# A change to a kernel

A Trainium2 kernel in raw Bass. Each change is traced through the code before it is run; then its result is given, and at the end why.

## The inputs

The reference program's inputs, by name, type and shape:

~~~text
x: float32 [4, 512, 128]
ctx_1024: float32 [4, 77, 128]
mask_1x1xSxS2_ik1: int32 [1, 1, 512, 77]
mask_BxS2_bf1: bool [4, 77]
L0_attn_W_charge: float32 [1, 128]
L0_attn_b_charge: float32 [1]
L0_attn_W_shell: float32 [64, 128]
L0_attn_b_shell: float32 [64]
L0_attn_omega: float32 [32, 64]
L0_attn_rff_bias: float32 [32]
L0_attn_W_combine: float32 [64, 320]
L0_attn_W_v: float32 [128, 128]
L0_attn_b_v: float32 [128]
L0_attn_W_out: float32 [128, 128]
L0_attn_b_out: float32 [128]
L0_attn_log_temp: float32 []
L0_xattn_w_q: float32 [128, 128]
L0_xattn_w_k: float32 [128, 128]
L0_xattn_w_v: float32 [128, 128]
L0_xattn_w_o: float32 [128, 128]
L0_ffn_W_r: float32 [128, 128]
L0_ffn_W_k: float32 [128, 128]
L0_ffn_W_v: float32 [128, 128]
L0_ffn_mu_r: float32 [128]
L0_ffn_mu_k: float32 [128]
L1_attn_w_qkv: float32 [384, 128]
L1_attn_w_proj: float32 [128, 128]
L1_attn_b_proj: float32 [128]
L1_xattn_W: float32 [128, 256]
L1_xattn_b: float32 [128]
L1_ffn_ln_g: float32 [128]
L1_ffn_ln_b: float32 [128]
L1_ffn_router_w: float32 [128, 8]
L1_ffn_up_W: float32 [8, 128, 512]
L1_ffn_up_b: float32 [8, 512]
L1_ffn_down_W: float32 [8, 512, 128]
L1_ffn_down_b: float32 [8, 128]
L1_ffn_spec0_W: float32 [2, 512, 512]
L1_ffn_spec0_b: float32 [2, 512]
L1_ffn_ln0_g: float32 [2, 512]
L1_ffn_ln0_b: float32 [2, 512]
L1_ffn_spec1a_W: float32 [2, 512, 256]
L1_ffn_spec1a_b: float32 [2, 256]
L1_ffn_spec1b_W: float32 [2, 256, 512]
L1_ffn_spec1b_b: float32 [2, 512]
L1_ffn_ln1_g: float32 [2, 512]
L1_ffn_ln1_b: float32 [2, 512]
L1_ffn_spec2_W: float32 [2, 512, 512]
L1_ffn_spec2_b: float32 [2, 512]
L2_attn_Wq: float32 [128, 128]
L2_attn_bq: float32 [128]
L2_attn_Wk: float32 [128, 128]
L2_attn_bk: float32 [128]
L2_attn_Wv: float32 [128, 128]
L2_attn_bv: float32 [128]
L2_attn_Wo: float32 [128, 128]
L2_attn_bo: float32 [128]
L2_xattn_g_x: float32 [128]
L2_xattn_b_x: float32 [128]
L2_xattn_g_l: float32 [128]
L2_xattn_b_l: float32 [128]
L2_xattn_w_q: float32 [128, 512]
L2_xattn_w_kv: float32 [128, 1024]
L2_xattn_w_out: float32 [512, 128]
L2_xattn_g_o: float32 [128]
L2_xattn_b_o: float32 [128]
L2_ffn_clip_x: float32 [1]
L2_ffn_clip_down: float32 [1]
L2_ffn_w_gate: float32 [352, 128]
L2_ffn_w_up: float32 [352, 128]
L2_ffn_w_down: float32 [128, 352]
L3_attn_w_qkv: float32 [384, 128]
L3_attn_w_proj: float32 [128, 128]
L3_xattn_Wq: float32 [128, 128]
L3_xattn_bq: float32 [128]
L3_xattn_Wk: float32 [128, 128]
L3_xattn_bk: float32 [128]
L3_xattn_Wv: float32 [128, 128]
L3_xattn_bv: float32 [128]
L3_xattn_Wo: float32 [128, 128]
L3_xattn_bo: float32 [128]
L3_ffn_router_w: float32 [8, 128]
L3_ffn_experts_bias: float32 [8]
L3_ffn_w1: float32 [8, 128, 256]
L3_ffn_w3: float32 [8, 128, 256]
L3_ffn_w2: float32 [8, 256, 128]
L3_ffn_sw1: float32 [1, 128, 256]
L3_ffn_sw3: float32 [1, 128, 256]
L3_ffn_sw2: float32 [1, 256, 128]
~~~

## The kernel

This version passes the check below. Parts that the changes do not touch are left out, as marked.

~~~python
from contextlib import ExitStack
import concourse.bass as bass
import numpy as np
from concourse import mybir
ALU = mybir.AluOpType
ACT = mybir.ActivationFunctionType
AX = mybir.AxisListType.X
F32 = mybir.dt.float32
BF16 = mybir.dt.bfloat16
I32 = mybir.dt.int32
U8 = mybir.dt.uint8
U32 = mybir.dt.uint32
P = 128
B, S, SC = 4, 512, 77
CP = 96
NT = S // P
# ... lines 17 to 20 left out
BT = B
NEG = -float(2 ** 100)
# ... lines 23 to 25 left out
class Count:
    def __init__(self, eng, sem):
        self.eng, self.sem, self.n = eng, sem, 0
# ... lines 29 to 31 left out
    def wait(self):
        self.eng.wait_ge(self.sem, self.n)
class Core:
    def __init__(self, nc, ctx):
        self.nc, self.ctx, self.used = nc, ctx, None
        self.PS = ctx.enter_context(nc.psum_tensor("PS", [P, 8, 512], F32))
        self.X = self.sb("X", [P, BT * NT, P])
# ... lines 39 to 46 left out
        self.causal_b = self.sb("causal_b", [P, P], BF16)[:, :]
        self.causalT_b = self.sb("causalT_b", [P, P], BF16)[:, :]
    def sb(self, name, shape, dt=F32):
        return self.ctx.enter_context(self.nc.sbuf_tensor(name, shape, dt))
    def xt(self, b):
        return self.XT[:, b, 1:S + 1]
    def stage(self, name, signals, body, also=()):
        nc = self.nc
        with ExitStack() as own:
            held = ExitStack()
            sems = [held.enter_context(nc.semaphore(f"{name}_{s}")) for s in signals + ["statted", "rooted", "xt_copied"]]
            *_, self.statted, self.rooted, self.copied = sems
            self.clear()
            outer, self.ctx = self.ctx, own
# ... lines 61 to 63 left out
            self.ctx = outer
# ... lines 65 to 81 left out
    def norm_half_stats(self, y, step, b, h):
        v = self.nc.vector
        if y is not None:
            step(v.tensor_tensor(self.R[:, b, h], y, self.X[:, b * NT + h.start:b * NT + h.stop, :], ALU.add))
# ... lines 86 to 95 left out
    def norm_half_apply(self, dve, normed, b, n, i):
# ... lines 97 to 100 left out
        for t in range(h.start, h.stop):
            v.tensor_scalar(self.X[:, b * NT + t, :], self.R[:, b, t, :], self.MV[:, b, t, 0:1], self.rstd[:, b, t:t + 1],
# ... lines 103 to 115 left out
    def norm_tensor(self, pe, normed, turned, b, n):
        for i, h in enumerate(HALVES):
            if n:
                pe.wait_ge(self.copied, 2 * n + i - 1)
            for t in range(h.start, h.stop):
                pe.wait_ge(normed, n * NT + t + 1)
                ins = self.nc.tensor.transpose(self.PS[:, 2 + i, t * P:(t + 1) * P], self.X[:, b * NT + t, :], self.ident)
# ... lines 123 to 128 left out
class Dispatch:
    TILES = B * S * 2 // P + 7
    def __init__(self, k, name, d, rows, placed):
# ... lines 132 to 142 left out
        self.expert_i = k.sb(name + "_expert_i", [P, T], I32)
# ... lines 144 to 146 left out
        self.place_i = k.sb(name + "_place_i", [P, 2 * N], I32)
        self.row_i = k.sb(name + "_row_i", [P, 2 * N], I32)
        self.tile_i = k.sb(name + "_tile_i", [P, 2 * N], I32)
# ... lines 150 to 157 left out
        self.to = k.sb(name + "_to", [P, T], U32)
# ... lines 159 to 163 left out
    def constants_vector(self, step):
        v = self.k.nc.vector
        step.eng.wait_ge(self.d["landed"], 16)
# ... lines 167 to 223 left out
    def spread_vector(self, step, tiled, spread):
# ... lines 225 to 228 left out
        step.eng.wait_ge(tiled, 1)
# ... lines 230 to 247 left out
    def list_vector(self, step, bank, known):
        v, T = self.k.nc.vector, self.TILES
        ids = bank[:, 0:T]
        step(v.tensor_scalar(self.shift[:, :], ids, float(B * S) + 0.5, -float(B * S), ALU.is_gt, ALU.mult))
# ... lines 252 to 263 left out
CAUSAL = (
    ('L', 0, 0, 0), ('L', 0, 0, 1), ('V', -1, 2, 1), ('A', 1, 0, 0), ('X', -1, 3), ('L', 0, 0, 2), ('A', 1, 1, 0), ('L', 0, 0, 3),
    ('A', 1, 2, 0), ('B', 0, 0, 0), ('F', -2), ('B', 0, 0, 1), ('A', 1, 2, 1), ('B', 0, 0, 2), ('A', 1, 3, 0), ('B', 0, 0, 3),
    ('B', 0, 1, 0), ('A', 1, 3, 1), ('X', 0, 0), ('P', 1), ('B', 0, 1, 1), ('B', 0, 1, 2), ('Q', 2, 1), ('V', -1, 3, 1), ('B', 0, 1, 3),
    ('B', 0, 2, 0), ('Q', 2, 0), ('B', 0, 2, 1), ('B', 0, 2, 2), ('K', 2, 0), ('V', 0, 0, 1), ('B', 0, 2, 3), ('X', 0, 1), ('B', 0, 3, 0),
    ('T', 1), ('X', 0, 2), ('K', 2, 1), ('B', 0, 3, 1), ('B', 0, 3, 2), ('V', 0, 1, 1), ('A', 2, 0, 1), ('B', 0, 3, 3), ('A', 2, 1, 1),
# ... lines 270 to 275 left out
FULL = (
    ('B', 0, 0, 0), ('B', 0, 0, 1), ('V', -1, 2, 2), ('B', 0, 0, 2), ('A', 1, 0, 0), ('B', 0, 0, 3), ('Q', 2, 0), ('B', 0, 1, 0),
    ('A', 1, 1, 1), ('B', 0, 1, 1), ('Q', 2, 1), ('A', 1, 2, 1), ('B', 0, 1, 2), ('B', 0, 1, 3), ('K', 2, 0), ('A', 1, 3, 0),
    ('B', 0, 2, 0), ('B', 0, 2, 1), ('A', 1, 3, 1), ('K', 2, 1), ('B', 0, 2, 2), ('P', 1), ('V', 0, 0, 2), ('A', 2, 0, 1), ('B', 0, 2, 3),
    ('B', 0, 3, 0), ('F', -2), ('T', 1), ('B', 0, 3, 1), ('B', 0, 3, 2), ('A', 2, 1, 0), ('B', 0, 3, 3), ('A', 2, 2, 0),
# ... lines 281 to 286 left out
def attention16(k, name, w, cross=None, mask=None, causal=False):
# ... lines 288 to 305 left out
    def projections(b):
        return [("J", b, i) for i in range(4 if causal else 3)] if b < BT else []
# ... lines 308 to 341 left out
    for m in range(NG if crossed else 0):
# ... lines 343 to 345 left out
        base += [("B", m, 0, 0)] + nxt[:1] + [("B", m, 0, 1)]
        base += [("T", m + 1)] if m + 1 < NG else []
        base += [("V", m - 1, 0, 1)] if m else []
        base += [("B", m, 0, 2)] + nxt[1:] + [("B", m, 0, 3)]
# ... lines 350 to 352 left out
    else:
        group, batch = (CAUSAL, CAUSAL_BATCH) if causal else (FULL, FULL_BATCH)
# ... lines 355 to 380 left out
    last_b = lambda m: ub["B", m, len(KT) - 1, HG - 1]
# ... lines 382 to 386 left out
    clips = {u[1:]: i + 1 for i, u in enumerate([u for u in order if u[0] == "X"])}
    home = lambda m, kt: HG * ((m * ROUND + kt) % sets)
    def body(block, projected, high_made, rest_made, middle_made, low_made, zeroed, v_taken, stack_ready, taken_a,
# ... lines 390 to 398 left out
        Mp = k.sb(name + "Mp", [P, 2, NT, P], BF16)
# ... lines 400 to 403 left out
        if causal:
# ... lines 405 to 413 left out
        def _(pe):
            pe.wait_ge(w["landed"], 16)
            mm = nc.tensor.matmul
            def emptied(u):
# ... lines 418 to 427 left out
                if kind == "K" and not causal:
# ... lines 429 to 439 left out
            for u in order:
# ... lines 441 to 485 left out
                elif kind == "A":
# ... lines 487 to 489 left out
                    if u == first_a[m]:
                        mine = [x for x in gathers(m) + (gathers(m - 1) if crossed and m % 2 else [])]
                        pe.wait_ge(taken_a, max(uq[x] for x in mine) + 1)
                        if not causal:
                            pe.wait_ge(taken_v, max(uk[x] for x in mine if x in uk) + 1)
                    pp = 2 * g + hp
                    if crossed:
                        for par in range(2):
                            for t in range(NT):
                                ins = mm(PS[:, bank + par, t * nk:(t + 1) * nk], QS[:, pp, t * P:(t + 1) * P], keys(m)[:, pp, par, :],
                                         start=True, stop=not mask, skip_group_check=True)
                            if mask:
                                ins = mm(PS[:, bank + par, 0:NT * nk], k.ident_b, mask[0].rearrange("p t n -> p (t n)"), start=False,
                                         stop=True, skip_group_check=True)
                    else:
                        kc = (qt + 1) * P if causal else nk
                        for par in range(2):
                            o = PS[:, bank + par, 0:kc]
                            ins = mm(o, QS[:, pp, qt * P:(qt + 1) * P], keys(m)[:, pp, par, 0:kc], start=True, stop=not causal)
                            if causal:
                                ins = mm(o[:, qt * P:kc], k.ident_b, k.causal_b, start=False, stop=True)
                    ins.then_inc(pair_ready, 1)
                elif kind == "T":
                    pe.wait_ge(max_split, m + 1)
                    for hp in range(2):
                        for qt in range(NT):
                            ins = mm(PS[:, bank + hp, qt * P:(qt + 1) * P], Mp[:, hp, qt, :], k.ident_b, start=True, stop=True)
                    ins.then_inc(pair_ready, 1)
                elif kind in "BL":
# ... lines 519 to 530 left out
                    q0 = kt * P if causal else 0
                    if kind == "L":
                        ins = mm(o, k.maxrows[:, par, :], QS[:, pp, :], start=True, stop=True)
                    else:
                        k0, kn = KT[kt]
                        o = o[0:kn, q0:S]
                        ins = mm(o, keys(m)[:, pp, par, k0:k0 + kn], QS[:, pp, q0:S], start=True, stop=not (mask or causal))
                        if mask:
                            ins = mm(o, k.ident_b[0:kn, 0:kn], mask[1], start=False, stop=True)
                        if causal:
                            ins = mm(o[:, 0:P], k.ident_b, k.causalT_b, start=False, stop=True)
                    ins.then_inc(s_ready, 1)
                elif kind == "V":
                    b = m // G
                    va = Va[:, b % 2]
                    for kt in range(u[2], u[2] + u[3]):
                        if m == 0 and kt == 0:
                            pe.wait_ge(zeroed, 4)
                        if kt == 0 and g == 0:
                            pe.wait_ge(v_taken, b + 1)
                            if causal:
                                pe.wait_ge(v_summed, b + 1)
                        if causal:
                            pe.wait_ge(clipped, clips[m, kt])
                        else:
                            pe.wait_ge(exp_done, ub["B", m, kt, HG - 1] + 1)
                        if kt == 0 and m >= 1:
                            pe.wait_ge(o_copied, m)
                        q0 = kt * P if causal else 0
                        if causal and kt == 1:
# ... lines 561 to 590 left out
                elif kind == "N":
                    b = u[1]
                    for t in range(NT):
                        pe.wait_ge(normed, b * NT + t + 1)
                        ins = nc.tensor.transpose(PS[:, own, t * P:(t + 1) * P], k.X[:, b * NT + t, :], k.ident)
                    ins.then_inc(turned, 1)
        @block.gpsimd
        def _(pool):
# ... lines 599 to 603 left out
            g.memset(Mp[:, :, :, :], 0.0).then_inc(zeroed, 1)
# ... lines 605 to 612 left out
        def _(act):
            for u in order:
# ... lines 615 to 627 left out
                elif kind in "QK":
# ... lines 629 to 643 left out
                    else:
                        if m >= G:
                            act.wait_ge(s_ready, last_b(m - G) + 1)
                        if causal:
# ... lines 648 to 651 left out
                elif kind in "BL":
# ... lines 653 to 662 left out
                    else:
# ... lines 664 to 666 left out
                        kn, q0 = KT[kt][1], kt * P if causal else 0
# ... lines 668 to 684 left out
        def _(dve):
# ... lines 686 to 690 left out
            for u in order:
                kind, m = u[0], u[1]
                g = m % G
                if kind == "J":
# ... lines 695 to 707 left out
                    if i == 2:
# ... lines 709 to 715 left out
                        if causal:
# ... lines 717 to 725 left out
                elif kind == "K" and not causal:
# ... lines 727 to 738 left out
                elif kind == "A":
# ... lines 740 to 746 left out
                    else:
                        kc = (qt + 1) * P if causal else nk
                        v.tensor_reduce(M[:, m % 2, qt, 2 * hp:2 * hp + 2], PS[:, bank:bank + 2, 0:kc], AX, ALU.max,
                                        negate=True).then_inc(pair_free, 1)
                elif kind == "P":
# ... lines 752 to 755 left out
                    if causal:
# ... lines 757 to 759 left out
                    high, middle, low = (Mp[:, :, :, 32 + i:P:64] for i in range(3))
# ... lines 761 to 772 left out
                elif kind == "X":
                    kt = u[2]
                    dve.wait_ge(exp_done, ub["B", m, kt, HG - 1] + 1)
                    e = E[:, home(m, kt):home(m, kt) + HG, kt * P:S]
                    v.scalar_tensor_tensor(e, e, 1.0, LB[:, m % 2, :, kt * P:S], ALU.min, ALU.max).then_inc(clipped, 1)
                elif kind == "F":
# ... lines 779 to 784 left out
                    if causal:
# ... lines 786 to 808 left out
CROSS = (
    (("O", -1, 0), ("F", -2), ("X", 0, 0, 0), ("O", -1, 1), ("X", 0, 0, 1), ("S", 1, 0), ("X", 0, 1, 0), ("X", 0, 1, 1), ("S", 1, 1)),
    {0: ((6, ("Q", 1)),), 1: ((0, ("Y", -1, 0)), (5, ("C", -1, 1)), (8, ("W", -1, 1)),), 2: ((4, ("Y", -1, 1)), (5, ("N", -1, 0)), (7, ("N", -1, 1)),), 3: ((4, ("C", 0, 0)), (7, ("W", 0, 0)),)},
)
def cross_attention(k, name, w, mask=None):
# ... lines 814 to 830 left out
    before = dict(zip(singles[1:], singles))
    def body(block, kb_ready, kb_made, ks_first, ks_rest, q_ready, q_taken, v_ready, v_taken, s_ready, maxed, shifted, exped, e_turned,
# ... lines 833 to 844 left out
        def _(pe):
            mm = nc.tensor.matmul
            pe.wait_ge(w["landed"], 16)
# ... lines 848 to 859 left out
            for u in order:
# ... lines 861 to 863 left out
                if kind == "K":
                    mm(PS[:, 5, 0:BT * SC], w["wk"], k.CT[:, :, :].rearrange("p b n -> p (b n)"), start=True, stop=True).then_inc(kb_ready, 1)
                elif kind == "V":
                    for b in range(BT):
                        o = PS[0:SC, 4, b * P:(b + 1) * P]
                        ins = mm(o, k.CT[:, b, :], w["wv"], start=True, stop=bias["bv"] is None)
# ... lines 870 to 874 left out
                elif kind == "S":
# ... lines 876 to 885 left out
                    for g in range(2):
                        if mask is not None:
                            mm(PS[:, 2 * (n % 2) + g, 0:CW], k.ident_b, mask[:, qt:qt + 1, :].broadcast_to([P, HG, SC]), start=True, stop=False,
                               skip_group_check=True)
                    for half in range(2):
                        for g in range(2):
                            c0, rows = qt * P + 64 * half, slice(64 * g, 64 * g + 64)
                            ins = mm(PS[64 * half:64 * half + 64, 2 * (n % 2) + g, 0:CW], Q[rows, b % 2, c0:c0 + 64],
                                     KS[rows, b, HG * p:HG * p + HG, :].rearrange("p j n -> p (j n)"), start=mask is None, stop=True,
                                     skip_group_check=True)
                    ins.then_inc(s_ready, 1)
                elif kind == "X":
# ... lines 898 to 945 left out
                elif kind == "N":
                    h = u[2]
                    for t in range(2):
                        pe.wait_ge(normed, b * NT + 2 * h + t + 1)
                        ins = nc.tensor.transpose(PS[:, 7, t * P:(t + 1) * P], k.X[:, b * NT + 2 * h + t, :], k.ident)
                    ins.then_inc(turned, 1)
        @block.gpsimd
        def _(pool):
# ... lines 954 to 957 left out
            pool.wait_ge(w["landed"], 16)
# ... lines 959 to 965 left out
        def _(act):
            act.wait_ge(w["landed"], 16)
            for u in order:
# ... lines 969 to 985 left out
                elif kind == "X":
# ... lines 987 to 1008 left out
        def _(dve):
            v = nc.vector
            step = Count(dve, steps)
            dve.wait_ge(w["landed"], 16)
# ... lines 1013 to 1036 left out
                elif kind == "W":
                    h = u[2]
                    dve.wait_ge(out_ready, 2 * b + h + 1)
                    k.norm_half_stats(PS[:, 7, 0:2 * P].rearrange("p (t d) -> p t d", d=P), step, b, HALVES[h])
                elif kind == "Y":
                    k.norm_half_apply(dve, normed, b, b, u[2])
    k.stage(name, ["kb_ready", "kb_made", "ks_first", "ks_rest", "q_ready", "q_taken", "v_ready", "v_taken", "s_ready", "maxed", "shifted",
                   "exped", "e_turned", "et_taken", "o_ready", "o_copied", "o_turned", "c_done", "c_turned", "c_taken", "out_ready", "steps", "normed", "turned",
                   "zeroed", "xt_made"], body)
def charge_attention(k, w, finish_constants):
    nc, PS = k.nc, k.PS
    PI = float(np.nextafter(np.float32(np.pi), np.float32(0)))
    C1 = 6.28125
    C2 = float(np.float32(np.float32(2 * np.pi - C1).view(np.uint32) & np.uint32(0xFFFFF000)).astype(np.uint32).view(np.float32))
    C3 = float(2 * np.pi - C1 - C2)
    ROUND = 1.5 * 2 ** 23
    NS, NM = 64, 5
    WIDE = P + NS + 1
    def units(first, step):
# ... lines 1056 to 1058 left out
    pe_order = units("P0 T0 J0 X0 F0", "P1 A0 T1 M0 J1 S0 V0 X1 C0 W0 F1 N0")
    act_order = units("P0 T0 J0 X0 F0", "P1 T1 S0 J1 C0 X1 N0")
    dve_order = units("P0 T0 J0 X0 F0", "P1 A0 T1 M0 J1 X1 V0 W0 F1 Y0")
    pool_order = units("P0 T0 J0 X0 F0", "P1 Y0")
    def body(block, projected, sq_made, squared, scaled, charged, v_taken, shell_turned, shell_taken, angles, angled, waved, powered, multiplied, spread,
# ... lines 1064 to 1076 left out
        phiQ = k.sb("phiQ", [P, S])
        phiK = k.sb("phiK", [P, S])
        V0 = k.sb("V0", [P, 3, NT, P + 1])
        Mp = k.sb("Mp0", [P, NT, 65])
# ... lines 1081 to 1092 left out
        def _(pe):
            mm = nc.tensor.matmul
            pe.wait_ge(w["landed"], 16)
            for kind, b in pe_order:
# ... lines 1097 to 1119 left out
                elif kind == "X":
# ... lines 1121 to 1132 left out
                elif kind == "A":
# ... lines 1134 to 1136 left out
                    for qt in range(NT):
# ... lines 1138 to 1140 left out
                        mm(PS[:, 3 + qt, 0:kc], phiQ[:, qt * P:kc], phiK[:, 0:kc], start=True, stop=False)
                        mm(PS[:, 3 + qt, qt * P:kc], k.ident_b, k.causal_b, start=False, stop=True).then_inc(a_ready, 1)
                elif kind == "M":
                    pe.wait_ge(maxed, NT * (b + 1))
                    for qt in range(NT):
                        ins = nc.tensor.transpose(PS[0:65, 7, qt * P:(qt + 1) * P], Mp[:, qt, :], k.ident)
                    ins.then_inc(t_ready, 1)
                elif kind == "S":
                    pe.wait_ge(aug_done, b + 1)
                    for kt in range(NT):
                        q0 = kt * P
                        mm(PS[:, 3 + kt, q0:S], phiK[:, q0:q0 + P], phiQ[:, q0:S], start=True, stop=False)
                        mm(PS[:, 3 + kt, q0:q0 + P], k.ident_b, k.causalT_b, start=False, stop=True).then_inc(s_ready, 1)
                elif kind == "V":
                    for qt in range(NT):
                        pe.wait_ge(exp_done, NT * b + qt + 1)
                        o = PS[:, 7 if qt < 2 else 3, qt % 2 * 256:qt % 2 * 256 + P + 1]
                        for kt in range(qt + 1):
                            ins = mm(o, E[:, kt, qt * P:(qt + 1) * P], V0[:, b % 3, kt, :], start=(kt == 0), stop=(kt == qt))
# ... lines 1160 to 1171 left out
                elif kind == "N":
                    for t in range(NT):
                        pe.wait_ge(normed, b * NT + t + 1)
                        ins = nc.tensor.transpose(PS[:, 6, t * P:(t + 1) * P], k.X[:, b * NT + t, :], k.ident)
# ... lines 1176 to 1188 left out
        def _(act):
# ... lines 1190 to 1193 left out
            for kind, b in act_order:
                if kind == "P":
# ... lines 1196 to 1204 left out
                    nc.scalar.copy(tiles(V0[:, b % 3, :, 0:P]), PROJ[:, :, :, 0:P]).then_inc(v_taken, 1)
# ... lines 1206 to 1215 left out
                elif kind == "X":
# ... lines 1217 to 1232 left out
                elif kind == "N":
                    act.wait_ge(turned, b + 1)
                    nc.scalar.copy(k.xt(b), PS[:, 6, :]).then_inc(xt_made, 1)
                    finish_constants(act, None, b)
        @block.vector
        def _(dve):
            v = nc.vector
            step = Count(dve, steps)
            dve.wait_ge(w["landed"], 16)
            step(v.tensor_scalar(tc[:, 1:2], w["temp"], -1.0, None, ALU.mult))
            step.wait()
            v.tensor_tensor(tc[:, 0:1], w["temp"], tc[:, 1:2], ALU.max).then_inc(temp_abs, 1)
            step(v.tensor_scalar(tc[:, 3:4], w["temp"], 0.0, 0.1, ALU.max, ALU.add))
# ... lines 1246 to 1257 stand in the diff
                        dve.wait_ge(scaled, b)
                    dve.wait_ge(sq_made, b + 1)
                    v.tensor_reduce(ss[:, :], sq[:, :, :], AX, ALU.add).then_inc(squared, 1)
                elif kind == "T":
                    raw = PROJ[:, :, :, P:P + NS]
                    dve.wait_ge(v_taken, b + 1)
                    dve.wait_ge(rooted, 2 * b + 2)
# ... lines 1265 to 1270 stand in the diff
                        dve.wait_ge(waved, b)
                    step(v.tensor_tensor(th[:, :, :], PS[:, 0, 0:NT * NS].rearrange("p (t n) -> p t n", t=NT), over_tiles(w["rbias"]), ALU.add))
                    step.wait()
                    step(v.scalar_tensor_tensor(kk[:, :, :], th[:, :, :], 1.0 / (2 * np.pi), over_tiles(w["quarter"]), ALU.mult, ALU.add))
                    step.wait()
# ... lines 1276 to 1290 left out
                elif kind == "X":
# ... lines 1292 to 1297 left out
                elif kind == "F":
# ... lines 1299 to 1308 left out
                    step(v.memset(phiQ[64:65, :], 0.0))
                    v.scalar_tensor_tensor(phiQ[0:64, :], PS[0:64, 1, :], tc[0:64, 5:6], decay[:, 0, :], ALU.mult, ALU.mult)
                    step.wait()
                    v.tensor_tensor(phiK[0:64, :], PS[0:64, 1, :], decay[:, 1, :], ALU.mult).then_inc(phi_cut, 1)
                elif kind == "A":
                    if b:
                        dve.wait_ge(t_ready, b)
                    for qt in range(NT):
                        dve.wait_ge(a_ready, NT * b + qt + 1)
                        v.tensor_reduce(Mp[:, qt, 64:65], PS[:, 3 + qt, 0:(qt + 1) * P], AX, ALU.max, negate=True).then_inc(maxed, 1)
                elif kind == "M":
                    dve.wait_ge(t_ready, b + 1)
                    v.tensor_copy(phiQ[64:65, :], PS[64:65, 7, :]).then_inc(aug_done, 1)
# ... lines 1322 to 1335 left out
                elif kind == "Y":
                    k.norm_apply(dve, normed, b, b)
                    if b == 0:
                        finish_constants(None, dve, 0)
    k.stage("l0a", ["projected", "sq_made", "squared", "scaled", "charged", "v_taken", "shell_turned", "shell_taken", "angles", "angled", "waved", "powered",
# ... lines 1341 to 1343 left out
def mixing_ffn(k, w):
    nc, PS = k.nc, k.PS
    def body(block, scaled, mixed_r, mixed_k, r_ready, k_ready, rectified, gated, acted, kv_ready, gated_done, steps, normed, turned, om_made):
# ... lines 1347 to 1355 left out
        def _(pe):
            mm = nc.tensor.matmul
            pe.wait_ge(w["landed"], 16)
# ... lines 1359 to 1417 left out
        def _(dve):
            v = nc.vector
            step = Count(dve, steps)
            dve.wait_ge(w["landed"], 16)
# ... lines 1422 to 1451 left out
def context_sum(k, w):
    nc, PS = k.nc, k.PS
    def body(block, summed, out_ready, steps, normed, turned):
# ... lines 1455 to 1457 left out
        def _(pe):
            mm = nc.tensor.matmul
            pe.wait_ge(w["landed"], 16)
# ... lines 1461 to 1479 left out
        def _(dve):
            v = nc.vector
            step = Count(dve, steps)
            step(v.tensor_reduce(cs[:, :], k.CT[:, :, :], AX, ALU.add))
# ... lines 1484 to 1493 left out
def experts_one(k, w, d, weights, tails, tails_made, bias_rows, bias_in, fold, rows, placed, gathered, scattered, ahead):
# ... lines 1495 to 1500 left out
    def body(block, nx_stat, nx_root, nx_ready, rows_out, turned_x, affined, routed, shifted, exped, marked, counted, found, flagged,
# ... lines 1502 to 1595 left out
        def _(pe):
# ... lines 1597 to 1610 left out
            pe.wait_ge(w["landed"], 16)
            pe.wait_ge(fold["landed"], 16)
# ... lines 1613 to 1770 left out
        def _(act):
            act.wait_ge(w["landed"], 16)
            act.wait_ge(fold["landed"], 16)
# ... lines 1774 to 1841 left out
            for b in range(BT):
                lo = B * S + b * S
# ... lines 1844 to 1854 left out
        def _(dve):
# ... lines 1856 to 1859 left out
            for b in range(BT):
                x = k.X[:, b * NT:(b + 1) * NT, :]
# ... lines 1862 to 1867 left out
            for b in range(BT):
                x = k.X[:, b * NT:(b + 1) * NT, :]
# ... lines 1870 to 1987 left out
            for i in range(T + 1):
# ... lines 1989 to 2000 left out
                if i == 1:
                    dve.wait_ge(rows_out, 64)
                    v.tensor_tensor(k.R[:, :, :, :].rearrange("p b t d -> p (b t) d"), k.X[:, :, :], k.X[:, :, :], ALU.add).then_inc(doubled, 1)
# ... lines 2004 to 2025 left out
BLOCK = (("X", 0, 1), ("K", 2), ("S", 1, 0), ("C", -1), ("O", 0, 0), ("Q", 2), ("S", 1, 1), ("V", 1, 0), ("W", -1), ("O", 0, 1),
         ("Y", -1), ("X", 1, 0), ("V", 1, 1), ("N", -2))
def block_attention(k, w):
# ... lines 2029 to 2041 left out
    before = {u: singles[i - 2] if i >= 2 else None for i, u in enumerate(singles)}
    def body(block, bias_made, k_ready, q_ready, v_ready, k_taken, q_taken, v_taken, s_ready, maxed, shifted, exped, e_turned,
# ... lines 2044 to 2056 left out
        def _(pe):
            mm = nc.tensor.matmul
            pe.wait_ge(w["landed"], 16)
# ... lines 2060 to 2073 left out
            for u in order:
# ... lines 2075 to 2111 left out
                elif kind == "X":
# ... lines 2113 to 2143 left out
                elif kind == "N":
                    for t in range(NT):
                        pe.wait_ge(normed, b * NT + t + 1)
                        ins = nc.tensor.transpose(PS[:, own, t * P:(t + 1) * P], k.X[:, b * NT + t, :], k.ident)
# ... lines 2148 to 2157 left out
        def _(act):
            act.wait_ge(w["landed"], 16)
            for u in order:
# ... lines 2161 to 2195 left out
                elif kind == "X":
# ... lines 2197 to 2213 left out
        def _(dve):
            v = nc.vector
            step = Count(dve, steps)
            dve.wait_ge(w["landed"], 16)
# ... lines 2218 to 2256 left out
def latent_attention(k, w):
# ... lines 2258 to 2299 left out
    def body(block, stat, root, l_ready, projected, taken_a, taken_v, zeroed, a_ready, max_ready,
# ... lines 2301 to 2332 left out
        def _(pe):
            mm = nc.tensor.matmul
            pe.wait_ge(w["landed"], 16)
# ... lines 2336 to 2445 left out
        def _(act):
            act.wait_ge(w["landed"], 16)
# ... lines 2448 to 2503 left out
        def _(dve):
# ... lines 2505 to 2507 left out
            def misc(u):
                kind, b = u[0], u[1]
                x = k.X[:, b * NT:(b + 1) * NT, :]
# ... lines 2511 to 2552 left out
                elif kind == "X":
# ... lines 2554 to 2604 left out
def experts_two(k, w, d, weights, rows, placed, gathered, scattered, out):
# ... lines 2606 to 2611 left out
    def body(block, routed, lg_copied, pair_spread, exped, g_ready, silued, eo_done, d_ready, y_done, steps, normed, stored,
# ... lines 2613 to 2631 left out
        def _(sp):
            sp.dma_start(rows.rearrange("(n p) d -> p n d", p=P), k.X[:, :, :]).then_inc(rows_out, 16)
# ... lines 2634 to 2643 left out
            for b in range(BT):
                sp.wait_ge(normed, NT * (b + 1))
                sp.dma_start(out[b:b + 1].rearrange("o (t p) d -> p (o t) d", p=P), k.X[:, b * NT:(b + 1) * NT, :]).then_inc(stored, 16)
            sp.wait_ge(stored, 16 * BT)
        @block.tensor
        def _(pe):
# ... lines 2650 to 2689 left out
            pe.wait_ge(w["landed"], 16)
# ... lines 2691 to 2737 left out
        def _(act):
# ... lines 2739 to 2768 left out
            for b in range(BT):
                lo = B * S + b * S
# ... lines 2771 to 2778 left out
        def _(dve):
# ... lines 2780 to 2786 left out
            def shared_out(b):
                dve.wait_ge(d_ready, 2 * b + 2)
                y = PS[:, 7, :].rearrange("p (t d) -> p t d", t=NT)
                v.tensor_tensor(k.R[:, b], y, k.X[:, b * NT:(b + 1) * NT, :], ALU.add).then_inc(y_done, 1)
# ... lines 2791 to 2859 left out
def quantised_ffn(k, w, ahead):
# ... lines 2861 to 2875 left out
    def quantise_weights(block, exped, wq_done, t_ready, t_taken, part_max, all_max, zeroed, steps):
# ... lines 2877 to 2899 left out
        def _(act):
            act.wait_ge(w["landed"], 16)
# ... lines 2902 to 2905 left out
        def _(dve):
            v = nc.vector
            step = Count(dve, steps)
            dve.wait_ge(w["landed"], 16)
            v.tensor_reduce(sc[:, 5:6], k.X[:, :, :], mybir.AxisListType.XY, ALU.max, apply_absolute_value=True).then_inc(part_max, 1)
# ... lines 2911 to 2946 left out
    def gate_up(block, xq_done, x_turned, xq_taken, g_ready, silued, h_done, steps):
# ... lines 2948 to 2983 left out
        def _(dve):
            v = nc.vector
            step = Count(dve, steps)
            def cut(b):
# ... lines 2988 to 2990 left out
                x = k.X[:, b * NT:(b + 1) * NT, :].rearrange("p t d -> p (t d)")
# ... lines 2992 to 3086 left out
def decoder_kernel(nc, dram, places, out):
    with ExitStack() as ctx:
        def pack(own, kind, name):
            a = dram[f"{kind}_{name}"]
            t = own.enter_context(nc.sbuf_tensor(f"{kind}_{name}_sb", list(a.shape), F32))
            at = places[kind, name]
            w = {key: t[:, lo:lo + n] for key, (lo, n) in at.items()}
            w["landed"] = ctx.enter_context(nc.semaphore(f"landed_{kind}_{name}"))
            w["load"] = (t[:, :], a)
            return w
        k = Core(nc, ctx)
        const = pack(ctx, "cols", "const")
        k.ident, k.ones, k.l0 = (const[n] for n in ("ident", "ones", "l0"))
        k.decay = dram["decay"]
        k.m100, k.experts = const["l0"], const["experts"]
        k.CT = k.sb("CT", [P, BT, SC])
        k.CN = k.sb("CN", [SC, BT, P])
# ... lines 3104 to 3110 stand in the diff
        nb = P * dram["biases"].shape[1]
        biases = k.sb("biases", [P, nb], BF16)
        k.bias = {key: biases[:, at:at + n] for key, (at, n) in places["biases"].items()}
        def indirect(name):
            return [[ctx.enter_context(nc.semaphore(f"{name}_{what}{j}")) for j in range(n)] for what, n in (("gathered", 8), ("scattered", 4))]
        def load(eng, w):
            eng.dma_start(*w["load"], max_dma_last_dim=8192).then_inc(w["landed"], 16)
        l2f = pack(ctx, "cols", "l2f")
        l1f = pack(ctx, "cols", "l1f")
# ... lines 3120 to 3144 stand in the diff
                    load(sp, W[n])
                for late in (l1f, disp, l2f, fold1):
                    load(sp, late)
                sp.wait_ge(bias_split, 16 * len(BIAS_ROWS))
# ... lines 3149 to 3156 stand in the diff
            @block.gpsimd
            def _(pool):
                nc.gpsimd.memset(biases[:, :], 0.0).then_inc(zeroed, 1)
# ... lines 3160 to 3171 stand in the diff
                step = Count(dve, steps)
                step(v.memset(k.XT[:, :, 0:1], 0.0))
                step(v.memset(k.mhalf[:, :], -0.5))
                dve.wait_ge(bias_landed, 16)
                v.tensor_copy(bias_p[:, 0, :], bias_c[:, :]).then_inc(high_made, 1)
                dve.wait_ge(high_made, 1)
                step(v.tensor_tensor(bias_c[:, :], bias_c[:, :], bias_p[:, 0, :], ALU.subtract))
                step.wait()
                v.tensor_copy(bias_p[:, 1, :], bias_c[:, :]).then_inc(middle_made, 1)
                dve.wait_ge(middle_made, 1)
                v.tensor_tensor(bias_p[:, 2, :], bias_c[:, :], bias_p[:, 1, :], ALU.subtract).then_inc(low_made, 1)
# ... lines 3183 to 3206 stand in the diff
                dve.wait_ge(kmask_clear, 1)
                v.tensor_scalar(k.kmask_b[0:1, :, 0:SC], kmask_u[:, :, :], -1.0, -NEG, ALU.add, ALU.mult)
        with ExitStack() as one:
# ... lines 3210 to 3215 stand in the diff
            mixing_ffn(k, W["l0f"])
            attention16(k, "l1a", W["l1a"])
            context_sum(k, W["l1x"])
        with ExitStack() as two:
            second = ["l2a", "l2x"]
            W = {n: pack(two, "cols", n) for n in second}
            def second_ahead(sp):
                for n in second:
                    load(sp, W[n])
            rows = nc.dram_tensor("mixed_rows", (B * S, P), F32).ap()
            placed = nc.dram_tensor("mixed_out", (2 * B * S + Dispatch.TILES * P, P), F32).ap()
            tails = nc.dram_tensor("mixed_tails", dram["tails1"].shape, F32).ap()
            bias_rows = nc.dram_tensor("mixed_biases", (3, 8 * S), BF16).ap()
            gathered, scattered = indirect("l1f")
            experts_one(k, l1f, disp, dram["experts1"], tails, dram["tails1"], bias_rows, dram["bias1"], fold1,
# ... lines 3231 to 3233 left out
        with ExitStack() as three:
# ... lines 3235 to 3239 left out
            outer = k.ctx
            with ExitStack() as own:
                k.ctx = own
                quantised_ffn(k, l2f, third_ahead)
            k.ctx = outer
            attention16(k, "l3a", W["l3a"], causal=True)
            cross_attention(k, "l3x", W["l3x"])
            rows = nc.dram_tensor("expert_rows", (B * S, P), F32).ap()
            placed = nc.dram_tensor("expert_out", (2 * B * S + Dispatch.TILES * P, P), F32).ap()
            gathered, scattered = indirect("l3f")
            experts_two(k, W["l3f"], disp, dram["experts3"], rows, placed, gathered, scattered, out)
        k.settle()
def stack_terms():
    terms = [(0, 0, 0), (0, 1, 8), (1, 0, 16), (1, 1, 24), (0, 2, 40), (2, 0, 48)]
# ... lines 3254 to 3256 left out
    for qpart, kpart, at in terms:
# ... lines 3258 to 3262 left out
    return np.concatenate([o.reshape(P, 6 * P), rows, own, aug[:, None]], 1).astype(np.float32)
# ... lines 3264 to 3266 left out
def chunks(w):
    return w.reshape(-1, P, w.shape[-1]).transpose(1, 0, 2).reshape(P, -1)
def dispatch_constants():
# ... lines 3270 to 3272 left out
    return dict(earlier=i[:, None] < i[None, :], iota=np.broadcast_to(i, (P, P)), ids=np.broadcast_to(P * n, (P, len(n))),
                one_up=i[:, None] + 1, dump=2 * B * S + 1 + i[:, None] + P * np.arange(Dispatch.TILES), full=np.broadcast_to(P * np.arange(16), (P, 16)),
                upto=np.broadcast_to((e[None, :] <= e[:, None]).reshape(1, 64), (P, 64)), experts=np.broadcast_to(e, (P, 8)))
# ... lines 3276 to 3279 left out
def packs(a):
# ... lines 3281 to 3290 left out
    cols["l0a"] = dict(wall=np.concatenate([a["L0_attn_W_v"].T, sh, a["L0_attn_W_charge"].T], 1),
# ... lines 3292 to 3298 left out
                       temp=np.broadcast_to(a["L0_attn_log_temp"].reshape(1, 1), (P, 1)))
# ... lines 3300 to 3333 left out
    return cols, {n: b.reshape(1, -1) for n, b in biases.items()}
def mixed_experts(a):
    f = "L1_ffn_"
    per = lambda x: x.reshape(-1, P).T
# ... lines 3338 to 3354 left out
    fold = dict(s1bT=np.concatenate([chunks(np.concatenate([a[f + "spec1b_W"][j].T, a[f + "spec1b_b"][j][:, None]], 1)) for j in range(2)], 1),
                down=np.concatenate([chunks(a[f + "down_W"][e]) for e in kinds1], 1),
                g1=per(a[f + "ln1_g"]), b1=per(a[f + "ln1_b"]), downb=first_row.reshape(P, 2 * P))
    return np.concatenate(weights), np.concatenate(tails), biases.reshape(P, 32), fold
def kernel(**inputs):
# ... lines 3360 to 3363 left out
    arrays, dram, places = lay_out(nc, a)
    out = nc.dram_tensor("out", (B, S, P), F32, kind="ExternalOutput").ap()
    decoder_kernel(nc, dram, places, out)
    r = run(nc, [arrays], core_ids=[0])
    return r.results[0]["out"]
def lay_out(nc, a):
    cols, biases = packs(a)
    i, t = np.arange(P), np.arange(S)
    later = np.where(i[None, :] > i[:, None], NEG, 0.0)
    decay = np.broadcast_to(np.stack([np.exp(-0.03 * t), np.exp(0.03 * t)]), (64, 2, S))
    mask = a["mask_1x1xSxS2_ik1"].reshape(S, SC)
# ... lines 3375 to 3381 stand in the diff
    arrays["experts1"], arrays["tails1"], arrays["bias1"], fold = mixed_experts(a)
    places = {}
    def put(packed):
        at, where = 0, {}
        for key, w in packed.items():
            where[key] = (at, w.shape[1])
            at += w.shape[1]
        return where, np.concatenate([np.asarray(w, np.float32) for w in packed.values()], 1)
    for name, parts in cols.items():
        places["cols", name], arrays["cols_" + name] = put(parts)
    places["biases"], row = put(biases)
    places["cols", "fold1"], arrays["cols_fold1"] = put(fold)
    for n in ("experts1", "tails1", "bias1"):
        arrays[n] = arrays[n].astype(np.float32)
    arrays["biases"] = np.pad(row[0], (0, -row.shape[1] % P)).reshape(P, -1)
    arrays = {n: np.ascontiguousarray(x) for n, x in arrays.items()}
    dram = {n: nc.dram_tensor("in_" + n, x.shape, mybir.dt.from_np(x.dtype), kind="ExternalInput").ap() for n, x in arrays.items()}
    return {"in_" + n: x for n, x in arrays.items()}, dram, places
~~~

## The check

Each version is built for the chip and then run in the instruction-level simulator with its race detector on. The run must end, and the outputs must be finite and agree with the reference within bounds. A version can fail by a data race, a semaphore race, a deadlock, NaN or inf, wrong values, a read of memory that it has not written, or a refusal by the build. The simulator fills memory that was never written with NaN and refuses most reads of bytes that still belong to an earlier tile. The race detector takes semaphore waits and drains, with what follows from them, as order. Queue order serves between TensorE's matmuls and transposes, except in the row-tile case below; on another engine it does not order a compute instruction's write after an earlier compute instruction's read, whatever the distance. It also counts as data races, when nothing orders them, two engines on one PSUM bank and 32-partition quadrant, reads included; two matmuls from different row tiles of one tiling mode into one bank and quadrant; and two Pool instructions in which different Q7 cores both read or both write the same 16 partitions, the cores being counted from each operand's start partition. A wait on an engine's compute instruction covers its earlier compute instructions. Most reads of SBUF or PSUM bytes last written under another tensor's name are refused, padding included.

## Change 1, to the kernel above

~~~diff
--- before.py
+++ after.py
@@ -1246,12 +1246,13 @@
             step(v.memset(Qm[:, :, 0:1], 1.0))
             step(v.memset(tp[:, :, NM, :], 0.0))
             step(v.memset(snT[NS:P, :], 0.0))
-            step(v.memset(Mp[:, :, :], 0.0))
-            step(v.memset(phiQ[64:P, :], 0.0))
-            step(v.memset(phiK[64:P, :], 0.0))
-            step(v.memset(V0[:, :, :, P:P + 1], 1.0))
-            step.wait()
-            step(v.memset(phiK[64:65, :], 1.0))
+            def clear_rest():
+                step(v.memset(Mp[:, :, :], 0.0))
+                step(v.memset(phiQ[64:P, :], 0.0))
+                step(v.memset(phiK[64:P, :], 0.0))
+                step(v.memset(V0[:, :, :, P:P + 1], 1.0))
+                step.wait()
+                step(v.memset(phiK[64:65, :], 1.0))
             for kind, b in dve_order:
                 if kind == "P":
                     if b:
@@ -1265,6 +1266,8 @@
                     if b:
                         dve.wait_ge(shell_turned, b)
                     v.tensor_tensor(tiles(sn[:, :, :]), raw, tiles(ss[:, :].unsqueeze(2).broadcast_to([P, NT, NS])), ALU.mult).then_inc(scaled, 1)
+                    if b == 0:
+                        clear_rest()
                 elif kind == "J":
                     dve.wait_ge(angles, b + 1)
                     if b:
@@ -3104,7 +3107,6 @@
         mask_b = k.sb("mask_b", [P, NT, SC], BF16)
         kmask_u = k.sb("kmask_u", [1, BT, SC], U8)
         k.kmask_b = k.sb("kmask_b", [P, BT, CP], BF16)
-        mask_landed = ctx.enter_context(nc.semaphore("mask_landed"))
         k.gather = k.sb("gather", [P, H // 2, 2, 3, P], BF16)
         k.maxrows = k.sb("maxrows", [P, 2, P], BF16)
         k.isaug = k.sb("isaug", [P, 1])
@@ -3120,25 +3122,30 @@
         fold1 = pack(ctx, "cols", "fold1")
         disp = pack(ctx, "cols", "disp")
         landed = ctx.enter_context(nc.semaphore("inputs_landed"))
-        x_landed = ctx.enter_context(nc.semaphore("x_landed"))
+        x_landed = [ctx.enter_context(nc.semaphore(f"x_landed{b}")) for b in range(BT)]
+        mask_made = ctx.enter_context(nc.semaphore("mask_made"))
         kmask_clear = ctx.enter_context(nc.semaphore("kmask_clear"))
         def setup(block, bias_landed, high_made, middle_made, low_made, bias_split, zeroed, steps, turned):
             PS = k.PS
             nw = dram["biases"].shape[1]
             bias_c = k.sb("bias_c", [P, nw])
             bias_p = k.sb("bias_p", [P, 3, nw], BF16)
-            mask_i = k.sb("mask_i", [P, NT, SC], I32)
-            causal = k.sb("causal", [P, 2, P])
+            def load_x(eng, b):
+                eng.dma_start(k.X[:, b * NT:(b + 1) * NT, :], dram["x"][b]).then_inc(x_landed[b], 16)
             @block.sync
             def _(sp):
                 load(sp, const)
-                sp.dma_start(k.X[:, :, :], dram["x"].rearrange("o (t p) d -> p (o t) d", p=P)).then_inc(x_landed, 16)
-                sp.dma_start(causal[:, :, :], dram["causal"]).then_inc(mask_landed, 16)
+                load_x(sp, 0)
+                load_x(sp, 1)
                 load(sp, W["l0a"])
                 sp.wait_ge(zeroed, 1)
                 for i, (row, made) in enumerate(zip(BIAS_ROWS, (high_made, middle_made, low_made))):
                     sp.wait_ge(made, 1)
                     sp.dma_start(biases[row:row + 1, :], bias_p[:, i, :]).then_inc(bias_split, 16)
+                for b in range(BT):
+                    sp.wait_ge(x_landed[b], 16)
+                sp.wait_ge(W["l0a"]["landed"], 16)
+                sp.dma_start(causal[:, :, :], dram["causal"]).then_inc(landed, 16)
                 sp.dma_start(k.CN[:, :, :], dram["ctx"].rearrange("o s d -> s o d")).then_inc(landed, 16)
                 sp.dma_start(kmask_u[:, :, :], dram["kmask"].rearrange("o u s -> u o s")).then_inc(landed, 16)
                 for n in first[1:]:
@@ -3149,8 +3156,8 @@
             @block.tensor
             def _(pe):
                 pe.wait_ge(const["landed"], 16)
-                pe.wait_ge(x_landed, 16)
                 for b in range(BT):
+                    pe.wait_ge(x_landed[b], 16)
                     for t in range(NT):
                         ins = nc.tensor.transpose(PS[:, b, t * P:(t + 1) * P], k.X[:, b * NT + t, :], k.ident)
                     ins.then_inc(turned, 1)
@@ -3160,12 +3167,14 @@
             @block.scalar
             def _(act):
                 act.dma_start(bias_c[:, :], dram["biases"]).then_inc(bias_landed, 16)
-                act.dma_start(mask_i[:, :, :], dram["mask"]).then_inc(mask_landed, 16)
-                act.dma_start(terms[:, :], dram["terms"]).then_inc(landed, 16)
-                act.dma_start(k.CT[:, :, :], dram["ctxT"].rearrange("o p s -> p o s")).then_inc(landed, 16)
+                load_x(act, 2)
+                load_x(act, 3)
                 for b in (0, 2):
                     act.wait_ge(turned, b + 1)
                     nc.scalar.copy(k.xt(b), PS[:, b, :])
+                act.dma_start(terms[:, :], dram["terms"]).then_inc(landed, 16)
+                act.dma_start(mask_i[:, :, :], dram["mask"]).then_inc(landed, 16)
+                act.dma_start(k.CT[:, :, :], dram["ctxT"].rearrange("o p s -> p o s")).then_inc(landed, 16)
             @block.vector
             def _(dve):
                 v = nc.vector
@@ -3183,24 +3192,23 @@
                 dve.wait_ge(const["landed"], 16)
                 for o, i in ((k.ident_b, "ident"), (k.ones_b, "ones")):
                     step(v.tensor_copy(o, const[i]))
-                dve.wait_ge(mask_landed, 32)
-                step(v.tensor_copy(k.causal_b, causal[:, 0, :]))
-                step(v.tensor_copy(k.causalT_b, causal[:, 1, :]))
-                step(v.tensor_scalar(mask_b[:], mask_i[:], 0, -1.0, ALU.not_equal, ALU.add))
-                step.wait()
-                step(v.tensor_scalar(mask_b[:], mask_b[:], -NEG, None, ALU.mult))
                 for b in (1, 3):
                     dve.wait_ge(turned, b + 1)
                     v.tensor_copy(k.xt(b), PS[:, b, :])
         def finish_constants(act, dve, part):
             if act and part == 0:
-                act.wait_ge(landed, 64)
+                act.wait_ge(landed, 96)
             if act:
                 for pp in (2 * part, 2 * part + 1):
                     nc.scalar.mul(k.gather[:, pp].rearrange("p c i m -> p (c i m)"), terms[:, 0:6 * P], terms[:, 8 * P + pp:8 * P + pp + 1])
             if dve:
                 v = nc.vector
-                dve.wait_ge(landed, 64)
+                dve.wait_ge(landed, 96)
+                v.tensor_scalar(mask_b[:], mask_i[:], 0, -1.0, ALU.not_equal, ALU.add).then_inc(mask_made, 1)
+                v.tensor_copy(k.causal_b, causal[:, 0, :])
+                v.tensor_copy(k.causalT_b, causal[:, 1, :])
+                dve.wait_ge(mask_made, 1)
+                v.tensor_scalar(mask_b[:], mask_b[:], -NEG, None, ALU.mult)
                 v.tensor_copy(k.isaug[:, :], terms[:, -1:])
                 v.tensor_copy(k.maxrows[:, :, :].rearrange("p a m -> p (a m)"), terms[:, 6 * P:8 * P])
                 v.memset(k.kmask_b[:, :, :], 0.0).then_inc(kmask_clear, 1)
@@ -3210,6 +3218,8 @@
             first = ["l0a", "l0x", "l0f", "l1a", "l1x"]
             W = {n: pack(one, "cols", n) for n in first}
             terms = one.enter_context(nc.sbuf_tensor("terms", [P, 6 * P + 2 * P + H // 2 + 1], F32))
+            mask_i = one.enter_context(nc.sbuf_tensor("mask_i", [P, NT, SC], I32))
+            causal = one.enter_context(nc.sbuf_tensor("causal", [P, 2, P], F32))
             k.stage("setup", ["bias_landed", "high_made", "middle_made", "low_made", "bias_split", "zeroed", "steps", "turned"], setup)
             charge_attention(k, W["l0a"], finish_constants)
             cross_attention(k, "l0x", W["l0x"], mask_b[:, :, :])
@@ -3375,7 +3385,7 @@
     f = "L3_ffn_"
     experts3 = np.concatenate([a[f + "w1"], a[f + "w3"], a[f + "w2"].reshape(8, 2, P, P).transpose(0, 2, 1, 3).reshape(8, P, 2 * P)], 2)
     kmask = a["mask_BxS2_bf1"].view(np.uint8)
-    arrays = {"x": a["x"], "ctx": a["ctx_1024"], "ctxT": a["ctx_1024"].transpose(0, 2, 1),
+    arrays = {"x": a["x"].reshape(B, NT, P, P).transpose(0, 2, 1, 3), "ctx": a["ctx_1024"], "ctxT": a["ctx_1024"].transpose(0, 2, 1),
               "causal": np.stack([later, later.T], 1).astype(np.float32), "decay": decay.astype(np.float32), "terms": stack_terms(),
               "mask": mask.reshape(NT, P, SC).transpose(1, 0, 2),
               "kmask": kmask.reshape(B, 1, SC), "experts3": experts3.reshape(8 * P, 6 * P)}
~~~

### Trace

1. The hunks in order.
 - l0a vector prologue: six steps on `Mp`, `phiQ[64:P]`, `phiK[64:P]`, the `V0` column P and `phiK[64:65]` become `clear_rest()`.
 - Unit T, b == 0: calls `clear_rest()` after the `scaled` increment.
 - Core constants: `mask_landed` is gone.
 - Setup: `x_landed` becomes four semaphores and `mask_made` is new. The local `mask_i` and `causal` go. X is loaded per batch, 0 and 1 from SP, 2 and 3 from ACT. The causal DMA now increments `landed` and follows waits on X and l0a.
 - PE: waits `x_landed[b]` per batch.
 - ACT: terms, mask and CT DMAs come after its copies.
 - Vector setup: the casts to `causal_b`, `causalT_b` and `mask_b` are removed.
 - `finish_constants`: waits 96, and its vector part now makes `mask_b`, `causal_b` and `causalT_b`.
 - Scope `one`: holds `mask_i` and `causal`. Host: x is laid out as [B, P, NT, P].

2. Does `clear_rest` come early enough? `dve_order` begins "P0 T0 J0 X0 F0", so the call runs in T0, before F0. Its `step.wait()` completes the four memsets before `phiK[64:65]` is set to 1.0, so that write-after-write is ordered. F0 memsets `phiQ[64:65]`, waits on the whole step count, and only then issues the tensor_tensor that increments `phi_cut`. The row-64 writes are therefore complete before `phi_cut` reaches 1.

3. `Mp` is zeroed in T0. Unit A0 writes `Mp[:, qt, 64:65]` later. The `step.wait()` in F0 counts the `Mp` memset, which orders the two. ACT writes `V0[:, 0, :, 0:P]` in columns 0..127, and the memset covers column 128 only, so they are disjoint. PE reads column 128 in V0, after S0, which needs `aug_done`, which the vector engine raises in M0, after F0's wait. These moves close.

4. X shapes: `dram["x"][b]` is [128, 4, 128] and the destination `k.X[:, b*4:(b+1)*4, :]` is [128, 4, 128]. The host computes reshape(B, NT, P, P).transpose(0, 2, 1, 3), so entry [b, p, t, d] is token t*128+p, which matches the old `(t p)` view. Each semaphore counts one DMA of 16, and PE for b = 3 waits on `x_landed[3]`. Both issuing queues load disjoint parts of X. The Trainium skill's "DMA: Bandwidth & Descriptors" says only the full 16 proves landing, and each semaphore has one DMA, so no mixed count arises.

5. `landed` count: SP issues causal, CN and kmask, and ACT issues terms, mask and CT. That is six DMAs, 6*16 = 96, and both waits say 96. A full total is the only value waited for, so mixed order does no harm. The four old DMAs gave 64, and the two old `mask_landed` DMAs gave 32, so the sum agrees.

6. Could the queues deadlock? SP waits for `x_landed[2]` and `[3]`, issued by ACT near its start with no wait ahead. ACT then waits `turned` 1 and 3, which PE raises from const and X. SP had issued const before any wait. No cycle closes there.

7. Names and space: `mask_i` and `causal` are now locals of `decoder_kernel` bound before `k.stage("setup", ...)`, so the closures in `setup` and `finish_constants` resolve. They take 4*77*4 = 1232 and 2*128*4 = 1024 bytes a partition, now live through scope `one`. The total cannot be formed from the printed lines, and growth is small.

8. In-place `mask_b`: the first tensor_scalar increments `mask_made`, and `dve.wait_ge(mask_made, 1)` precedes the multiply. The two casts between touch other buffers. The reader is cross attention l0x, a later stage. That order holds.

9. Who reads `k.causal_b` and `k.causalT_b` first? Not only l1 onwards: inside l0a itself, PE unit A issues `mm(PS[:, 3 + qt, qt * P:kc], k.ident_b, k.causal_b, ...)`, and unit S issues one with `k.causalT_b`. The question is whether the new writes in `finish_constants` precede A0.

10. The vector call is in unit Y: `k.norm_apply(...)`, then `if b == 0: finish_constants(None, dve, 0)`. The vector step list is "P1 A0 T1 M0 J1 X1 V0 W0 F1 Y0". The body of `units` is left out, but the strings put A0 and M0 ahead of Y0 in one round.
 - Vector A0, qt = 0: `dve.wait_ge(a_ready, 1)`. That increment comes from the very matmul that reads `k.causal_b`.
 - Only after the four reductions, M0's copy, V0, W0 and F1 does the vector engine reach Y0 and write `causal_b`.
 So for b = 0, qt = 0..3, PE has read all of `causal_b` four times before its first write. S0's `causalT_b` read needs `aug_done` from M0 and is likewise ahead of Y0.

11. Might another writer exist? The only casts into these two were the removed setup lines, and the diff shows their new place once. ACT's calls `finish_constants(act, None, b)` do only the gather multiplies. `kmask_clear` is waited at 1 after its memset, which fits one vector call. Lines 1134-1136 and 1138-1140 are left out, but a wait there for the new writes would make a cycle with vector A0, and the diff adds no such wait. The buffers are allocated in `Core`, under their own names, so no earlier stage supplied bytes.

12. What follows: the A0 matmul multiplies identity by 128x128 bf16 values that nothing has written. The simulator's fill there is NaN, so the score banks 3..6 would take NaN if the read were let through.

13. Other consequence: PE A1 reads `causal_b` again. PE's N0 waits on `normed`, raised in `norm_apply` before the casts, and A1's inputs come from F1, also before Y0. No printed wait orders the Y0 cast before A1, so a race is possible there too. It is met later than A0.

14. Weighing: semaphore counts, X loads and the delayed clears hold. The certain fault on every schedule is the A0 read of `k.causal_b` before any write, ahead of the possible race at A1. NaN spreading is the consequence of the same read. The forecast is a refusal for a read of memory never written, with NaN as the nearest other name for it.

Verdict before the run: it reads memory that it has not written, or goes out of bounds (chance of passing: 3 in 100).

### Result

The version read memory that it had not written, or went out of bounds.

~~~text
RuntimeError: Attempt to read data for sbuf tensor causal_b (id: 15) accessed memory that's uninitialized
~~~

## Trying a fix

Steps 9 and 10 found this. The refused tensor `causal_b` is the operand of the `k.ident_b` matmul in PE unit A0, and its first cast waits in vector unit Y0. `id: 15` is only its tensor number. Step 13's A1 race and `causalT_b` in S0 share the cure: both casts ahead of F0's `phi_cut`.

~~~diff
--- before.py
+++ after.py
@@ -1310,4 +1310,6 @@
                     if b:
                         dve.wait_ge(s_ready, NT * b)
+                    if b == 0:
+                        finish_constants(None, dve, 0)
                     step(v.memset(phiQ[64:65, :], 0.0))
                     v.scalar_tensor_tensor(phiQ[0:64, :], PS[0:64, 1, :], tc[0:64, 5:6], decay[:, 0, :], ALU.mult, ALU.mult)
@@ -1340,5 +1342,5 @@
                     k.norm_apply(dve, normed, b, b)
                     if b == 0:
-                        finish_constants(None, dve, 0)
+                        finish_constants(None, dve, 1)
     k.stage("l0a", ["projected", "sq_made", "squared", "scaled", "charged", "v_taken", "shell_turned", "shell_taken", "angles", "angled", "waved", "powered",
                     "multiplied", "spread", "spread_taken", "phi_made", "exp_t", "ln_t", "phi_cut", "a_ready", "maxed", "t_ready",
@@ -3202,10 +3204,11 @@
                 for pp in (2 * part, 2 * part + 1):
                     nc.scalar.mul(k.gather[:, pp].rearrange("p c i m -> p (c i m)"), terms[:, 0:6 * P], terms[:, 8 * P + pp:8 * P + pp + 1])
-            if dve:
+            if dve and part == 0:
+                dve.wait_ge(landed, 96)
+                nc.vector.tensor_copy(k.causal_b, causal[:, 0, :])
+                nc.vector.tensor_copy(k.causalT_b, causal[:, 1, :])
+            if dve and part == 1:
                 v = nc.vector
-                dve.wait_ge(landed, 96)
                 v.tensor_scalar(mask_b[:], mask_i[:], 0, -1.0, ALU.not_equal, ALU.add).then_inc(mask_made, 1)
-                v.tensor_copy(k.causal_b, causal[:, 0, :])
-                v.tensor_copy(k.causalT_b, causal[:, 1, :])
                 dve.wait_ge(mask_made, 1)
                 v.tensor_scalar(mask_b[:], mask_b[:], -NEG, None, ALU.mult)
~~~

Both casts now precede the `phiK` write that raises `phi_cut`. PE A0 reads `phiK`, so its left-out wait likely covers that write and the earlier casts; S0 and A1 come later. The earlier wait for 96 cannot close a cycle, because all six DMAs are issued in setup. The mask work stays in Y0, behind the same wait. The remaining risk is a second fault that the refusal hid, such as an ordering in left-out lines. Chance of passing: 88 in 100.

The patched version passed the check.

The run confirms that both casts now precede their readers; it was not run on a chip. That A0 waits for `phi_cut` was inferred from left-out lines, and the run reports no race. The patch cures the fault but orders more than needed: F0 now waits for 96, so for five DMAs besides causal, giving up their overlap with F0 and later units. A semaphore for causal alone, with 80 for the rest, would avoid that.

## Why change 1 failed

The rule is the check's: bytes must be written before they are read. Unit order in the code decides it, since vector A0 waits for the increment of the very matmul that reads the mask. Before the change, setup cast both buffers after `dve.wait_ge(mask_landed, 32)`, ahead of the l0a stage. A chip would be harmed: A0 and then S0 would add whatever SBUF held in place of the causal mask.

The trace in hindsight. The forecast was right, by the real cause. Step 10 decided it, and step 9 found the early readers. One count is false: step 1 speaks of six steps moved into `clear_rest()`, but the diff moves five `step(...)` memsets and one `step.wait()`; nothing later rests on it. Recounted: 6*16 = 96, 1232 and 1024 bytes, four memsets before the wait in `clear_rest`. Step 11 leaned on left-out lines but closed them by the cycle argument. Step 13, a possible race at A1, rested on left-out waits and was not reached by the failing run; in the patched version the casts stand in F0, ahead of A1. The patched version's pass, with the moved clears, the X loads, the total of 96 and the mask path kept, supports steps 2 to 8.

To carry over. When a constant's initialisation is moved to a later unit or stage, list every reader of that buffer, including those in the stage that now hosts the write, and compare the engines' unit orders, and the waits between them, to see that the write is ordered before the first read.
